# A change to a kernel

A Trainium2 kernel in Tile for eight cores. Each change is traced through the code before it is run; then its result is given, and at the end why.

## The inputs

From the reference program:

~~~python
kernel_name = 'mk_adj_ffn_d1_adj_r2_57984c'
~~~

The reference program's inputs, by name, type and shape, before any split over the cores:

~~~text
x: bfloat16 [4096, 128]
adj: bfloat16 [4096, 4096]
L0_gnn_kernel: bfloat16 [128, 128]
L0_gnn_bias: bfloat16 [128]
L0_gnn_beta: bfloat16 [4096]
L0_ffn_Wr: bfloat16 [128, 64]
L0_ffn_br: bfloat16 [64]
L0_ffn_W1: bfloat16 [64, 128, 256]
L0_ffn_b1: bfloat16 [64, 256]
L0_ffn_W2: bfloat16 [64, 256, 128]
L0_ffn_b2: bfloat16 [64, 128]
~~~

## The kernel

This version passes the check below.

~~~python
from concourse import mybir, bass
from concourse.libnrt import PhysicalAddress, get_dma_mask_from_physical, logical_to_physical_core_id
from concourse.masks import make_identity, make_upper_triangular
A = mybir.AluOpType
F = mybir.ActivationFunctionType
bf = mybir.dt.bfloat16
f32 = mybir.dt.float32
u32 = mybir.dt.uint32
C = 16
YW = 130
def input_shard_spec():
    rows = ("core_a", "core_b", "hbm")
    return {"x": (rows, None), "adj": (rows, None), "L0_gnn_beta": (rows,)}
def kernel(tc, ins, outs):
    nc = tc.nc
    out = outs[0]
    groups = [list(range(8))]
    with (
        tc.sbuf_pool(name="const", bufs=1) as cst,
        tc.sbuf_pool(name="work", bufs=1) as sb,
        tc.psum_pool(name="ps", bufs=1) as ps,
    ):
        gk = cst.tile([128, 128], bf, name="gk")
        x_lin = sb.tile([128, 4, 128], bf, name="x_lin")
        x_own = sb.tile([128, 4, 128], bf, name="x_own")
        adj = [sb.tile([128, 4096], bf, name=f"adj{t}") for t in range(2)]
        av = ins["adj"][0:256, :].rearrange("(p t) j -> p t j", t=2)
        def load_adj(q, t, h):
            q.dma_start(out=adj[t][:, h * 2048:(h + 1) * 2048], in_=av[:, t, h * 2048:(h + 1) * 2048])
        nc.scalar.dma_start(out=gk[:], in_=ins["L0_gnn_kernel"][:, :])
        nc.sync.dma_start(out=x_lin[:], in_=ins["x"].rearrange("(b p) f -> p b f", p=128))
        nc.scalar.preload_act_table_set("natural_log_exp_and_others")
        load_adj(nc.sync, 0, 0)
        nc.sync.dma_start(out=x_own[:].rearrange("p (h t) f -> p h t f", t=2), in_=ins["x"].rearrange("(h p t) f -> p h t f", h=2, t=2))
        beta_bf = cst.tile([128, 4], bf, name="beta_bf")
        nc.sync.dma_start(out=beta_bf[:].rearrange("p (h t) -> p h t", t=2), in_=ins["L0_gnn_beta"].rearrange("(h p t) -> p h t", h=2, t=2))
        wr_bf = cst.tile([128, 64], bf, name="wr_bf")
        nc.sync.dma_start(out=wr_bf[:], in_=ins["L0_ffn_Wr"][:, :])
        load_adj(nc.sync, 0, 1)
        nc.sync.dma_start(out=adj[1][:, 0:1024], in_=av[:, 1, 0:1024])
        gb = cst.tile([128, 128], bf, name="gb")
        nc.sync.dma_start(out=gb[:], in_=ins["L0_gnn_bias"][:].unsqueeze(0).to_broadcast([128, 128]))
        br_bf = cst.tile([128, 64], bf, name="br_bf")
        nc.sync.dma_start(out=br_bf[:], in_=ins["L0_ffn_br"][:].unsqueeze(0).to_broadcast([128, 64]))
        b1r = cst.tile([8, 256], bf, name="b1r")
        b2r = cst.tile([8, 128], bf, name="b2r")
        w1 = cst.tile([128, 8, 256], bf, name="w1")
        w2 = cst.tile([128, 8, 2, 128], bf, name="w2")
        sp_pid = nc.sync.partition_id()
        nc.sync.dma_start(out=b1r[:], in_=ins["L0_ffn_b1"][bass.ds(sp_pid * 8, 8), :])
        nc.sync.dma_start(out=b2r[:], in_=ins["L0_ffn_b2"][bass.ds(sp_pid * 8, 8), :])
        def load_weights():
            own8 = bass.ds(sp_pid * 8, 8)
            nc.gpsimd.memset(w1[0:1, 0, 0:1], 0.0)
            nc.gpsimd.memset(w2[0:1, 0, 0, 0:1], 0.0)
            nc.sync.dma_start(out=w1[:], in_=ins["L0_ffn_W1"][own8, :, :].rearrange("e d h -> d e h"))
            nc.sync.dma_start(out=w2[:], in_=ins["L0_ffn_W2"][own8, :, :].rearrange("e (p k) f -> p e k f", k=2))
        tailb = ps.tile([128, 4, 128], f32, name="tailb")
        turn = [0]
        own_tail = []
        def tail(w=128, b=0):
            if b == 2:
                if not own_tail:
                    own_tail.append(ps.tile([128, 4, 128], f32, name="pt", bufs=3))
                t = own_tail[0]
            else:
                t = tailb
            turn[0] += 1
            return t[:, turn[0] % 4, 0:w]
        def bank():
            return ps.tile([128, 512], f32, name="acc", bufs=2)
        warm = cst.tile([128, 128], bf, name="warm")
        idb = cst.tile([128, 128], bf, name="idb")
        eps = cst.tile([128, 1], f32, name="eps")
        cen = cst.tile([128, 128], bf, name="cen")
        idf = cst.tile([128, 128], f32, name="idf")
        tri = cst.tile([128, 128], bf, name="tri")
        iota_e = cst.tile([128, 64], f32, name="iota_e")
        iota_c = cst.tile([128, 8, C, 8], bf, name="iota_c")
        ysend = sb.tile([128, 4, YW], bf, name="ysend")
        yself = sb.tile([128, 4, YW], bf, name="yself")
        def spin(n):
            idle = bank()
            for i in range(n):
                nc.tensor.matmul(idle[:, 0:128], lhsT=warm[:], rhs=warm[:], start=True, stop=True)
        def constants():
            nc.vector.memset(warm[:], 0.0)
            make_identity(nc, idb[:])
            nc.vector.memset(eps[:], 1e-5)
            nc.vector.memset(one[:], 1.0)
            nc.vector.memset(ysend[:, :, 128:YW], 1.0)
            for h in range(2):
                nc.gpsimd.memset(ev[h][:], 0.0)
            nc.vector.memset(yself[:, :, 128:YW], 1.0)
            spin(16)
            nc.vector.tensor_scalar(cen[:], idb[:], -1.0 / 128, None, op0=A.add)
        def more_constants():
            nc.gpsimd.tensor_copy(idf[:], idb[:])
            make_upper_triangular(nc, tri[:])
            nc.gpsimd.iota(iota_c[:], [[0, 8], [1, C], [0, 8]], base=1, channel_multiplier=0, allow_small_or_imprecise_dtypes=True)
            nc.gpsimd.iota(iota_e[:], [[1, 64]], base=0, channel_multiplier=0, allow_small_or_imprecise_dtypes=True)
        def rstd_of(out_ap, var_ap):
            nc.scalar.activation(out_ap, var_ap, F.Ln, bias=eps[:, 0:1])
            nc.scalar.activation(out_ap, out_ap, F.Exp, scale=-0.5)
        yall = sb.tile([128, 8, 4 * YW], bf, name="yall")
        mk = lambda n: [sb.tile([128, 8, 2, C, 8], bf, name=f"{n}{h}") for h in range(2)]
        rx, sx, ry, sy = mk("rx"), mk("sx"), mk("ry"), mk("sy")
        ob = [sb.tile([128, 2, 128], bf, name=f"ob{h}") for h in range(2)]
        ev = [sb.tile([128, 8, 256], bf, name=f"ev{h}") for h in range(2)]
        flat = lambda t: t[:].rearrange("p r t c e -> p r (t c e)")
        xb = sb.tile([128, 4, 128], f32, name="xb")
        mv = sb.tile([128, 12, 2], f32, name="mv")
        rs = sb.tile([128, 12], f32, name="rs")
        def stats(src, k):
            st = sb.tile([128, 6], f32, name="st", bufs=4)
            nc.vector.bn_stats(st[:], src)
            nc.vector.bn_aggr(mv[:, k, :], st[:])
        kh = cst.tile([128, 128], bf, name="kh")
        kl = cst.tile([128, 128], bf, name="kl")
        wrc = cst.tile([128, 64], f32, name="wrc")
        xT = sb.tile([128, 512], bf, name="xT")
        def times_k(dst, cols, scale):
            pks = [ps.tile([128, 2, 128], f32, name="mm", bufs=2) for _ in range(2)]
            for b in range(4):
                pk = pks[b // 2][:, b % 2, :]
                nc.tensor.matmul(pk, lhsT=cols(b), rhs=kh[:], start=True, stop=False)
                nc.tensor.matmul(pk, lhsT=cols(b), rhs=kl[:], start=False, stop=True)
            for b in range(4):
                pk = pks[b // 2][:, b % 2, :]
                if b >= 2:
                    nc.scalar.activation(dst[:, b, 0:128], pk, F.Copy, scale=scale[:, b:b + 1])
                else:
                    nc.vector.tensor_scalar(dst[:, b, 0:128], pk, scale[:, b:b + 1], None, op0=A.mult)
        def four_stats(src, k):
            st = sb.tile([128, 4, 6], f32, name="st4", bufs=2)
            for b in range(4):
                nc.vector.bn_stats(st[:, b, :], src[:, b, :])
            for b in range(4):
                nc.vector.bn_aggr(mv[:, k + b, :], st[:, b, :])
        def own():
            pxT = ps.tile([128, 4, 128], bf, name="pt", bufs=3)
            pkc = tail()
            for b in range(4):
                nc.tensor.transpose(pxT[:, b, :], x_lin[:, b, :], idb[:])
            nc.tensor.matmul(pkc, lhsT=cen[:], rhs=gk[:], start=True, stop=True)
            nc.scalar.copy(xT[:], pxT[:].rearrange("p b q -> p (b q)"))
            st = sb.tile([128, 4, 6], f32, name="st4", bufs=2)
            for b in range(3):
                nc.vector.bn_stats(st[:, b, :], x_lin[:, b, :])
            nc.vector.tensor_copy(kh[:], pkc)
            nc.vector.bn_stats(st[:, 3, :], x_lin[:, 3, :])
            nc.vector.tensor_tensor(kl[:], pkc, kh[:], op=A.subtract)
            for b in range(4):
                nc.vector.bn_aggr(mv[:, b, :], st[:, b, :])
            rstd_of(rs[:, 0:4], mv[:, 0:4, 1])
            times_k(ysend, lambda b: xT[:, b * 128:(b + 1) * 128], rs[:, 0:4])
        def own_self():
            four_stats(x_own, 8)
            rstd_of(rs[:, 8:12], mv[:, 8:12, 1])
            times_k(yself, lambda b: xT[:].rearrange("f (h p t) -> f h t p", h=2, t=2)[:, b // 2, b % 2, :], rs[:, 8:12])
        beta = cst.tile([128, 4], f32, name="beta")
        br = cst.tile([128, 64], f32, name="br")
        dbeta = cst.tile([128, 4, 128], bf, name="dbeta")
        def own_rest():
            pw = tail(64)
            nc.tensor.matmul(pw, lhsT=cen[:], rhs=wr_bf[:], start=True, stop=True)
            nc.vector.tensor_copy(beta[:], beta_bf[:])
            for b in range(4):
                nc.vector.tensor_scalar(dbeta[:, b, :], idb[:], beta[:, b:b + 1], None, op0=A.mult)
            nc.vector.tensor_copy(wrc[:], pw)
            for b in range(4):
                nc.vector.tensor_tensor(xb[:, b, :], x_own[:, b, :], gb[:], op=A.add)
            nc.vector.tensor_copy(br[:], br_bf[:])
        aT = [sb.tile([128, 32, 128], bf, name=f"aT{t}") for t in range(2)]
        aT1 = sb.tile([128, 32, 256], bf, name="aTh")
        def T(b, g, dve):
            pt = ps.tile([128, 8, 128], bf, name="pt", bufs=3)
            for k in range(8):
                n = g * 8 + k
                nc.tensor.transpose(pt[:, k, :], adj[b][:, n * 128:(n + 1) * 128], idb[:])
            if dve:
                nc.vector.tensor_copy(aT[b][:, g * 8:(g + 1) * 8, :], pt[:])
            else:
                nc.scalar.copy(aT[b][:, g * 8:(g + 1) * 8, :], pt[:])
        def transposed_load(g):
            nc.sync.dma_start_transpose(aT1[:, g * 8:(g + 1) * 8, :], ins["adj"][256:512, g * 1024:(g + 1) * 1024])
        x1 = sb.tile([128, 4, 128], f32, name="x1")
        zb = sb.tile([128, 4, 128], bf, name="zb")
        sc = sb.tile([128, 4], f32, name="sc")
        S = [sb.tile([128, 8, C, 8], bf, name=f"S{b}") for b in range(4)]
        SG = [sb.tile([128, 8, C, 8], bf, name=f"SG{b}") for b in range(4)]
        m8 = sb.tile([128, 4, 8], f32, name="m8")
        lg = sb.tile([128, 4, 64], f32, name="lg")
        oh = sb.tile([128, 4, 2, 64], bf, name="oh")
        gt = sb.tile([128, 4, 64], bf, name="gt")
        gt2 = sb.tile([128, 4, 2, 64], bf, name="gt2")
        g = sb.tile([128, 3, 4], f32, name="g")
        gg = sb.tile([128, 4, 2], f32, name="gg")
        i8 = sb.tile([128, 4, 8], u32, name="i8")
        idx = sb.tile([128, 4, 2], f32, name="idx")
        one = cst.tile([128, 1], f32, name="one")
        sel = sb.tile([128, 4, 64], bf, name="sel")
        posm = sb.tile([128, 4, 64], bf, name="posm")
        accs = {}
        def Q(b, q):
            if q == 0:
                accs[b] = bank()
            pa = accs[b][:, 0:129]
            for n in range(q * 8, q * 8 + 8):
                r, c = divmod(n, 4)
                w = aT[b][:, n, :] if b < 2 else aT1[:, n, :].rearrange("p (q t) -> p t q", t=2)[:, b - 2, :]
                nc.tensor.matmul(pa, lhsT=w, rhs=yall[:, r, c * YW:c * YW + 129], start=(n == 0), stop=False)
            if q == 3:
                nc.tensor.matmul(pa, lhsT=dbeta[:, b, :], rhs=yself[:, b, 0:129], start=False, stop=True)
        def s0(b):
            pa = accs.pop(b)
            nc.vector.reciprocal(sc[:, b:b + 1], pa[:, 128:129])
            nc.vector.scalar_tensor_tensor(x1[:, b, :], pa[:, 0:128], sc[:, b:b + 1], xb[:, b, :], op0=A.mult, op1=A.add)
            stats(x1[:, b, :], 4 + b)
        def over_slots(ap):
            return ap.rearrange("p (r e) -> p r e", r=8).unsqueeze(2).to_broadcast([128, 8, C, 8])
        pls = {}
        def s1(b):
            k = 4 + b
            pz = tail(128, b)
            nc.tensor.transpose(pz, x1[:, b, :], idf[:])
            xT1 = sb.tile([128, 128], f32, name="xT1", bufs=2)
            nc.scalar.copy(xT1[:], pz)
            rstd_of(rs[:, k:k + 1], mv[:, k, 1:2])
            nc.gpsimd.tensor_scalar(zb[:, b, :], x1[:, b, :], mv[:, k, 0:1], rs[:, k:k + 1], op0=A.subtract, op1=A.mult)
            pls[b] = xT1
        def s2a(b):
            pl = tail(64, b)
            nc.tensor.matmul(pl, lhsT=pls.pop(b)[:], rhs=wrc[:], start=True, stop=True)
            pls[b] = pl
        def s2b(b):
            k = 4 + b
            nc.vector.scalar_tensor_tensor(lg[:, b, :], pls.pop(b), rs[:, k:k + 1], br[:], op0=A.mult, op1=A.add)
        def s2c(b):
            nc.vector.max(m8[:, b, :], lg[:, b, :])
        def s2d(b):
            nc.vector.tensor_scalar(sel[:, b, :], lg[:, b, :], m8[:, b, 1:2], None, op0=A.is_ge)
        def s2(b):
            s2a(b), s2b(b), s2c(b), s2d(b)
        def s3a(b):
            pr = tail(64, b)
            nc.tensor.matmul(pr, lhsT=tri[:], rhs=sel[:, b, :], start=True, stop=True)
            pls[b] = pr
        def s3b(b):
            nc.vector.tensor_tensor(posm[:, b, :], pls.pop(b), sel[:, b, :], op=A.mult)
            nc.vector.tensor_tensor(S[b][:], iota_c[:], over_slots(posm[:, b, :]), op=A.is_equal)
        def s3(b):
            s3a(b), s3b(b)
        def s4(b, on_dve=(False, False)):
            h, t = divmod(b, 2)
            for g in range(2):
                pd = bank() if b == 3 else ps.tile([128, 512], f32, name="mm", bufs=2)
                nc.tensor.matmul(pd[:], lhsT=zb[:, b, :],
                                 rhs=S[b][:, g * 4:(g + 1) * 4].rearrange("p r c e -> p (r c e)"), start=True, stop=True)
                d = sx[h][:, g * 4:(g + 1) * 4, t].rearrange("p r c e -> p r (c e)")
                if on_dve[g]:
                    nc.vector.tensor_copy(d, pd[:].rearrange("p (r f) -> p r f", r=4))
                else:
                    nc.scalar.copy(d, pd[:].rearrange("p (r f) -> p r f", r=4))
        G = [sb.tile([128, 8, 128], bf, name=f"G{b}") for b in range(4)]
        def pick(h):
            bs = slice(2 * h, 2 * h + 2)
            for b in (2 * h, 2 * h + 1):
                nc.vector.max_index(i8[:, b, :], m8[:, b, :], lg[:, b, :])
            nc.vector.tensor_copy(idx[:, bs], i8[:, bs, 0:2])
            nc.vector.tensor_tensor(
                oh[:, bs].rearrange("p t k e -> p (t k) e"),
                iota_e[:].unsqueeze(1).to_broadcast([128, 4, 64]),
                idx[:, bs].rearrange("p t k -> p (t k)").unsqueeze(2).to_broadcast([128, 4, 64]),
                op=A.is_equal,
            )
            nc.vector.tensor_tensor(g[:, 0, bs], m8[:, bs, 1], m8[:, bs, 0], op=A.subtract)
        def gates(h):
            bs = slice(2 * h, 2 * h + 2)
            nc.scalar.activation(g[:, 1, bs], g[:, 0, bs], F.Exp)
            nc.scalar.activation(g[:, 2, bs], g[:, 1, bs], F.Ln, bias=one[:, 0:1])
            nc.scalar.activation(gg[:, bs, 0], g[:, 2, bs], F.Exp, scale=-1.0)
            nc.gpsimd.tensor_tensor(gg[:, bs, 1], g[:, 1, bs], gg[:, bs, 0], op=A.mult)
            nc.gpsimd.tensor_tensor(
                gt2[:, bs].rearrange("p t k e -> p (t k) e"),
                oh[:, bs].rearrange("p t k e -> p (t k) e"),
                gg[:, bs].rearrange("p t k -> p (t k)").unsqueeze(2).to_broadcast([128, 4, 64]),
                op=A.mult,
            )
            nc.gpsimd.tensor_tensor(gt[:, bs], gt2[:, bs, 0, :], gt2[:, bs, 1, :], op=A.add)
        def gated(b, eng):
            eng.tensor_tensor(SG[b][:], S[b][:], over_slots(gt[:, b, :]), op=A.mult)
        def prep_gate(b, dve):
            pg = ps.tile([128, 8, 128], bf, name="pt", bufs=3)
            for r in range(8):
                nc.tensor.transpose(pg[:, r, :], SG[b][:, r].rearrange("p c e -> p (c e)"), idb[:])
            if dve:
                nc.vector.tensor_copy(G[b][:], pg[:])
            else:
                nc.scalar.copy(G[b][:], pg[:])
        bT = cst.tile([128, 3, 8], f32, name="bT")
        def biases():
            pb = ps.tile([128, 3, 8], bf, name="pt", bufs=3)
            for k in range(2):
                nc.tensor.transpose(pb[:, k, :], b1r[:].rearrange("e (h k) -> e k h", k=2)[:, k, :], idb[0:8, 0:8])
            nc.tensor.transpose(pb[:, 2, :], b2r[:], idb[0:8, 0:8])
            nc.vector.tensor_copy(bT[:], pb[:])
        hTs = {}
        def EA(h, e, act):
            mvg = rx[h][:, :, :, :, e].rearrange("p r t c -> p (r t c)")
            ph = ps.tile([128, 2, 256], f32, name="pt", bufs=3)
            hT = sb.tile([128, 2, 256], bf, name="hT", bufs=6)
            w1e = w1[:, e, :].rearrange("p (m k) -> p k m", k=2)
            for k in range(2):
                nc.tensor.matmul(ph[:, k, :], lhsT=w1e[:, k, :], rhs=mvg, start=True, stop=True)
            for k in range(2):
                if act:
                    nc.scalar.activation(hT[:, k, :], ph[:, k, :], F.Relu, bias=bT[:, k, e:e + 1])
                else:
                    nc.vector.tensor_scalar(hT[:, k, :], ph[:, k, :], bT[:, k, e:e + 1], 0.0, op0=A.add, op1=A.max)
            hTs[h, e] = hT
        def EB(h, e, act):
            hT = hTs.pop((h, e))
            py = (bank() if e % 2 else ps.tile([128, 512], f32, name="mm", bufs=2))[:, 0:256]
            for k in range(2):
                nc.tensor.matmul(py, lhsT=w2[:, e, k, :], rhs=hT[:, k, :], start=(k == 0), stop=(k == 1))
            d = sy[h][:, :, :, :, e].rearrange("p r t c -> p (r t c)")
            if not act:
                nc.vector.tensor_scalar(d, py, bT[:, 2, e:e + 1], None, op0=A.add)
            else:
                nc.scalar.activation(d, py, F.Identity, bias=bT[:, 2, e:e + 1])
        ybs = {}
        def CT(b, dve=None):
            h, t = divmod(b, 2)
            yb = sb.tile([128, 8, 128], bf, name="yb", bufs=2)
            for name, bufs, rr in (("pt", 3, range(0, 5)), ("mm", 2, range(5, 8))):
                py = ps.tile([128, len(rr), 128], bf, name=name, bufs=bufs)
                for j, r in enumerate(rr):
                    nc.tensor.transpose(py[:, j, :], ry[h][:, r, t].rearrange("p c e -> p (c e)"), idb[:])
                if dve if dve is not None else rr[0] == 0:
                    nc.vector.tensor_copy(yb[:, rr[0]:rr[-1] + 1, :], py[:])
                else:
                    nc.scalar.copy(yb[:, rr[0]:rr[-1] + 1, :], py[:])
            ybs[b] = yb
        def CM(b):
            h, t = divmod(b, 2)
            po = bank()[:, 0:128]
            yb = ybs.pop(b)
            for i, r in enumerate(range(8)):
                nc.tensor.matmul(po, lhsT=G[b][:, r, :], rhs=yb[:, r, :], start=(i == 0), stop=(i == 7))
            nc.vector.tensor_tensor(ob[h][:, t, :], po, x1[:, b, :], op=A.add)
        E = mybir.EngineType
        D, ACT = False, True
        def gather(cc, dst, src, s):
            inc = cc.remote_dma_broadcast_einops(dst, src, remote_sem=cc.sems[s], repeat="R p f -> S p R f")
            cc.wait_inc(cc.sems[s], inc, acquire=[dst])
        def to_first(cc, dst, src, s):
            for arm in tc.SwitchCoreId([E.Pool], n=128):
                rank = arm.logical % 8
                chip = arm.logical - rank
                phys = [logical_to_physical_core_id(chip + r, arm.node_id_4) for r in range(8)]
                masks = [get_dma_mask_from_physical(p, phys[0]) for p in phys]
                pa = PhysicalAddress.from_phys(phys[0], node_id=arm.node_id_4)
                cc.remote_dma(dst[:, rank, :], src, remote_sem=cc.sems[s], pid=pa.pnc, routing_id=pa.rid, dma_engine_mask=masks[rank])
                if rank == 0:
                    cc.wait_inc(cc.sems[s], sum(m.bit_count() for m in masks), acquire=[dst])
        def a2a(cc, dst, src, s):
            inc = cc.remote_dma_broadcast_einops(flat(dst), flat(src), remote_sem=cc.sems[s], rearrange="R p S f -> S p R f")
            cc.wait_inc(cc.sems[s], inc, acquire=[flat(dst)])
        with tc.manual_schedule(engines={E.PE, E.DVE, E.Activation, E.Pool, E.SP}):
            with tc.collective(replica_groups=groups, shared_outs=[yall[:]], sems=1) as ca:
                constants()
                own()
                gather(ca, yall[:], ysend[:].rearrange("p b f -> p (b f)"), 0)
            T(0, 0, True)
            own_self()
            T(0, 1, False)
            nc.scalar.dma_start(out=adj[1][:, 1024:2048], in_=av[:, 1, 1024:2048])
            T(0, 2, True), T(0, 3, False)
            more_constants()
            T(1, 0, True)
            own_rest()
            nc.sync.dma_start_transpose(aT[1][:, 16:32, :], av[:, 1, 2048:4096])
            for g4 in range(4):
                transposed_load(g4)
            spin(10)
            for q in range(4):
                Q(0, q)
            s0(0)
            T(1, 1, False)
            s1(0)
            Q(1, 0)
            s2(0)
            Q(1, 1)
            s3(0)
            Q(1, 2), Q(1, 3)
            s0(1)
            Q(2, 0)
            s1(1)
            Q(3, 0)
            s2(1)
            s4(0, (False, False))
            s3(1)
            biases()
            Q(2, 1), Q(3, 1)
            s4(1, (False, True))
            pick(0)
            Q(2, 2)
            with tc.collective(
                replica_groups=groups,
                shared_outs=[flat(rx[0]), flat(rx[1]), flat(ry[0]), flat(ry[1]), ev[0][:], ev[1][:]],
                sems=6,
            ) as cc:
                a2a(cc, rx[0], sx[0], 0)
                load_weights()
                Q(3, 2)
                Q(2, 3)
                s0(2)
                gates(0)
                Q(3, 3)
                s1(2)
                spin(8)
                s0(3)
                s2a(2)
                s1(3)
                spin(4)
                s2a(3)
                s2b(2), s2c(2), s2d(2), s2b(3), s2c(3), s2d(3)
                gated(0, nc.gpsimd)
                s3a(2)
                s3a(3)
                spin(4)
                EA(0, 0, ACT)
                s3b(2), s3b(3)
                s4(2, (False, True))
                s4(3, (False, True))
                EA(0, 1, ACT)
                a2a(cc, rx[1], sx[1], 1)
                gated(1, nc.gpsimd)
                EA(0, 2, D)
                EB(0, 0, ACT)
                EA(0, 3, D)
                EB(0, 1, ACT)
                pick(1)
                for e in range(4, 10):
                    if e < 8:
                        EA(0, e, e % 2 == 0)
                    if e == 6:
                        gates(1)
                    EB(0, e - 2, e % 2 == 0)
                a2a(cc, ry[0], sy[0], 2)
                gated(2, nc.gpsimd), gated(3, nc.gpsimd)
                for e in range(10):
                    if e < 8:
                        EA(1, e, e % 2 == 0)
                    if e > 1:
                        EB(1, e - 2, e % 2 == 1)
                a2a(cc, ry[1], sy[1], 3)
                prep_gate(0, True), prep_gate(1, False)
                CT(0, True)
                CT(1)
                CM(0)
                prep_gate(2, False)
                CM(1)
                ovw = out.rearrange("(r h p t) f -> h p r (t f)", r=8, h=2, t=2)
                to_first(cc, ev[0][:], ob[0][:].rearrange("p b f -> p (b f)"), 4)
                nc.sync.dma_start(out=ovw[0], in_=ev[0][:])
                prep_gate(3, True)
                CT(2), CT(3)
                CM(2), CM(3)
                to_first(cc, ev[1][:], ob[1][:].rearrange("p b f -> p (b f)"), 5)
                nc.sync.dma_start(out=ovw[1], in_=ev[1][:])
~~~

## The check

Each version is built for the chip and then run in the instruction-level simulator with its race detector on. The run must end, and the outputs must be finite and agree with the reference within bounds. A version can fail by a data race, a semaphore race, a deadlock, NaN or inf, wrong values, a read of memory that it has not written, or a refusal by the build. The simulator fills memory that was never written with NaN and refuses most reads of bytes that still belong to an earlier tile. Tile gives a tile its slot at its first write; tiles of one tag take their slots in the order in which the code first writes them, while other ready work may be reordered; a deadlock over slots is found when the kernel is built.

## Change 1, to the kernel above

~~~diff
--- before.py
+++ after.py
@@ -49,11 +49,11 @@
         sp_pid = nc.sync.partition_id()
         nc.sync.dma_start(out=b1r[:], in_=ins["L0_ffn_b1"][bass.ds(sp_pid * 8, 8), :])
         nc.sync.dma_start(out=b2r[:], in_=ins["L0_ffn_b2"][bass.ds(sp_pid * 8, 8), :])
-        def load_weights():
-            own8 = bass.ds(sp_pid * 8, 8)
-            nc.gpsimd.memset(w1[0:1, 0, 0:1], 0.0)
+        own8 = bass.ds(sp_pid * 8, 8)
+        def load_w1():
+            nc.sync.dma_start(out=w1[:], in_=ins["L0_ffn_W1"][own8, :, :].rearrange("e d h -> d e h"))
+        def load_w2():
             nc.gpsimd.memset(w2[0:1, 0, 0, 0:1], 0.0)
-            nc.sync.dma_start(out=w1[:], in_=ins["L0_ffn_W1"][own8, :, :].rearrange("e d h -> d e h"))
             nc.sync.dma_start(out=w2[:], in_=ins["L0_ffn_W2"][own8, :, :].rearrange("e (p k) f -> p e k f", k=2))
         tailb = ps.tile([128, 4, 128], f32, name="tailb")
         turn = [0]
@@ -248,7 +248,8 @@
             pls[b] = pr
         def s3b(b):
             nc.vector.tensor_tensor(posm[:, b, :], pls.pop(b), sel[:, b, :], op=A.mult)
-            nc.vector.tensor_tensor(S[b][:], iota_c[:], over_slots(posm[:, b, :]), op=A.is_equal)
+            for rr in (slice(0, 4), slice(4, 8)) if b > 1 else (slice(0, 8),):
+                nc.vector.tensor_tensor(S[b][:, rr], iota_c[:, rr], over_slots(posm[:, b, :])[:, rr], op=A.is_equal)
         def s3(b):
             s3a(b), s3b(b)
         def s4(b, on_dve=(False, False)):
@@ -290,14 +291,14 @@
             nc.gpsimd.tensor_tensor(gt[:, bs], gt2[:, bs, 0, :], gt2[:, bs, 1, :], op=A.add)
         def gated(b, eng):
             eng.tensor_tensor(SG[b][:], S[b][:], over_slots(gt[:, b, :]), op=A.mult)
-        def prep_gate(b, dve):
-            pg = ps.tile([128, 8, 128], bf, name="pt", bufs=3)
+        def prep_gate(b, eng):
+            pg = ps.tile([128, 8, 128], bf, name="tailb") if eng is nc.gpsimd else ps.tile([128, 8, 128], bf, name="pt", bufs=3)
             for r in range(8):
                 nc.tensor.transpose(pg[:, r, :], SG[b][:, r].rearrange("p c e -> p (c e)"), idb[:])
-            if dve:
-                nc.vector.tensor_copy(G[b][:], pg[:])
+            if eng is nc.scalar:
+                eng.copy(G[b][:], pg[:])
             else:
-                nc.scalar.copy(G[b][:], pg[:])
+                eng.tensor_copy(G[b][:], pg[:])
         bT = cst.tile([128, 3, 8], f32, name="bT")
         def biases():
             pb = ps.tile([128, 3, 8], bf, name="pt", bufs=3)
@@ -383,6 +384,7 @@
             nc.sync.dma_start_transpose(aT[1][:, 16:32, :], av[:, 1, 2048:4096])
             for g4 in range(4):
                 transposed_load(g4)
+            load_w1()
             spin(10)
             for q in range(4):
                 Q(0, q)
@@ -412,7 +414,7 @@
                 sems=6,
             ) as cc:
                 a2a(cc, rx[0], sx[0], 0)
-                load_weights()
+                load_w2()
                 Q(3, 2)
                 Q(2, 3)
                 s0(2)
@@ -423,49 +425,50 @@
                 s0(3)
                 s2a(2)
                 s1(3)
-                spin(4)
+                EA(0, 0, ACT)
                 s2a(3)
                 s2b(2), s2c(2), s2d(2), s2b(3), s2c(3), s2d(3)
                 gated(0, nc.gpsimd)
                 s3a(2)
                 s3a(3)
-                spin(4)
-                EA(0, 0, ACT)
+                EA(0, 1, ACT)
                 s3b(2), s3b(3)
                 s4(2, (False, True))
                 s4(3, (False, True))
-                EA(0, 1, ACT)
+                EA(0, 2, ACT)
                 a2a(cc, rx[1], sx[1], 1)
                 gated(1, nc.gpsimd)
-                EA(0, 2, D)
-                EB(0, 0, ACT)
+                EB(0, 0, D)
                 EA(0, 3, D)
                 EB(0, 1, ACT)
                 pick(1)
+                gates(1)
+                gated(2, nc.gpsimd)
                 for e in range(4, 10):
                     if e < 8:
                         EA(0, e, e % 2 == 0)
+                    EB(0, e - 2, e % 2 == 0)
                     if e == 6:
-                        gates(1)
-                    EB(0, e - 2, e % 2 == 0)
+                        prep_gate(0, nc.gpsimd)
                 a2a(cc, ry[0], sy[0], 2)
-                gated(2, nc.gpsimd), gated(3, nc.gpsimd)
+                gated(3, nc.gpsimd)
                 for e in range(10):
                     if e < 8:
                         EA(1, e, e % 2 == 0)
                     if e > 1:
                         EB(1, e - 2, e % 2 == 1)
+                    if e == 3:
+                        prep_gate(1, nc.gpsimd)
                 a2a(cc, ry[1], sy[1], 3)
-                prep_gate(0, True), prep_gate(1, False)
-                CT(0, True)
+                CT(0)
+                CM(0)
                 CT(1)
-                CM(0)
-                prep_gate(2, False)
                 CM(1)
+                prep_gate(2, nc.scalar)
+                prep_gate(3, nc.vector)
                 ovw = out.rearrange("(r h p t) f -> h p r (t f)", r=8, h=2, t=2)
                 to_first(cc, ev[0][:], ob[0][:].rearrange("p b f -> p (b f)"), 4)
                 nc.sync.dma_start(out=ovw[0], in_=ev[0][:])
-                prep_gate(3, True)
                 CT(2), CT(3)
                 CM(2), CM(3)
                 to_first(cc, ev[1][:], ob[1][:].rearrange("p b f -> p (b f)"), 5)
~~~

### Trace

1. The diff, hunk by hunk.
 - `load_weights` is split into `load_w1` (DMA into `w1`, its one-element memset gone) and `load_w2` (memset, then DMA into `w2`). `own8` moves outside.
 - `s3b`: for b > 1 the `is_equal` into `S[b]` is done in two halves of the r axis.
 - `prep_gate(b, eng)`: takes an engine. With `nc.gpsimd` the PSUM tile `pg` takes the name `tailb`, otherwise `pt`. The evacuation is `eng.copy` for scalar, else `eng.tensor_copy`.
 - `load_w1()` goes after the four transposed loads, before `spin(10)`.
 - `load_weights()` after the first `a2a` becomes `load_w2()`.
 - The expert section is reordered: two `spin(4)` go, `EA(0, 0..2)` move up, `EB(0, 0, D)`, `gates(1)` and `gated(2)` come earlier, `prep_gate(0, nc.gpsimd)` and `prep_gate(1, nc.gpsimd)` go inside the expert loops, and the closing section is reordered.

2. `w1`. Does any reader come before its write under the new name? `load_w1()` is called before `spin(10)`; the first reader is `EA(0, 0, ACT)` through `w1e = w1[:, e, :]`, much later in the code. The DMA covers `w1[:]`, shape [128, 8, 256], from eight experts of `[d, h]` rearranged to `d e h`. All bytes are written, so the lost memset of `w1[0:1, 0, 0:1]` leaves no hole. `w1` comes from `cst` with its own tag and bufs=1, so its slot belongs to no earlier tile. `own8` uses `sp_pid`, a value on `nc.sync`, and both DMAs are on `nc.sync`. Closed.

3. `w2`. `load_w2()` keeps the memset on gpsimd and then the DMA, a write after write on one tile that Tile orders. The first reader is `EB(0, 0, D)`, which follows in the code. Nothing changes for it.

4. `s3b` halves. For b = 2, `rr` is `slice(0, 4)` and then `slice(4, 8)`. `S[b][:, rr]` is [128, 4, 16, 8], `iota_c[:, rr]` is the same, and `over_slots(...)[:, rr]` slices a [128, 8, 16, 8] broadcast to [128, 4, 16, 8]. Together the two cover r = 0..7. For b = 0 and 1 one slice of 8 is the old form. The conditional in the `for` header parses as a choice between two tuples. `s4(2)` group g = 0 reads `S[b][:, 0:4]` and g = 1 reads `4:8`, both written by then. Values are unchanged.

5. `EA(0, 0, ACT)` before `s2a(3)`. Does `pt` have slots? `pt` has bufs=3. `own_tail[0]` takes a `pt` slot at its first write in `s1(2)` and keeps it until its last reader, `s3b(2)`. `EA(0, 0)` and `EA(0, 1)` take one slot each, and each is freed after its Relu pair on ScalarE. `EA(0, 2)` comes after `s4(3)`, hence after `s3b(2)`. At most three are held at a time: own_tail plus two. Each Relu needs `bT` from `biases()`, done earlier, and `rx[0]` from the exchange, whose `a2a` is issued earlier. `EA(0, 0)` on TensorE then holds back `s2a(3)` until `rx[0]` arrives; that arrival depends on `sx[0]`, produced by `s4(0)` and `s4(1)` before, so no cycle arises from it.

6. `hT` has bufs=6. `EA(0, 0..2)` hold three; `EB(0, 0)`, `EA(0, 3)`, `EB(0, 1)` follow. After `EA(0, 3)` three are held, and the loop at e = 4 adds one, then pops one. Six are never exceeded.

7. `gates(1)` before the loop reads `g[:, 0, 2:4]` and `oh[:, 2:4]`, written by `pick(1)` directly before. `gated(2, nc.gpsimd)` reads `gt[:, 2, :]`, written by gpsimd in `gates(1)`, and `S[2]`, written in `s3b(2)`. All are written under those names.

8. `prep_gate(0, nc.gpsimd)` and the slot. The tile is [128, 8, 128] bf16, 8·128·2 = 2048 bytes, one bank, and `tailb` is [128, 4, 128] f32, also 2048 bytes, bufs=1. The new tile takes the slot after the old `tailb` is released. The old one's last writer is `s3a(3)` (`tail(64, 3)` returns `tailb`, as b is not 2) and its last reader `s3b(3)`. Both stand before the loop, so the slot is freed before `prep_gate(0, ...)` at e = 6. The second such tile, in `prep_gate(1)`, waits for the first one's evacuation. No new bank is claimed: tailb 1, pt 3, acc 2, mm 2 make 8.

9. `prep_gate(0, nc.gpsimd)` and its operands. The lines that run are
 `nc.tensor.transpose(pg[:, r, :], SG[b][:, r]..., idb[:])` for r = 0..7, and then, since `eng is nc.scalar` is false,
 `eng.tensor_copy(G[b][:], pg[:])`, which is `nc.gpsimd.tensor_copy(G[0][:], pg[:])`. Can GpSimd read `pg`? `pg` is allocated from `ps`, which is `tc.psum_pool(name="ps", bufs=1)`, so the source of this copy is PSUM. The Trainium skill's PSUM page states that GpSimd has neither a read nor a write port to PSUM and that an operation there with a PSUM operand fails the back end's verifier. The engine is named explicitly, so no `nc.any` choice can move the copy to VectorE or ScalarE.

10. Is the call reached on every build? It stands under `if e == 6` in `for e in range(4, 10)`, a Python loop, so it is traced at e = 6 unconditionally. `prep_gate(1, nc.gpsimd)` under `if e == 3` in `range(10)` is a second one of the same form. In the version before, every gpsimd operation reads and writes SBUF only (among them `memset`, `iota`, `tensor_copy(idf, idb)`, `tensor_scalar` on `x1`, the gates), and the evacuations of `pg` ran on `nc.vector` or `nc.scalar`, both of which may read PSUM.

11. The remaining places, briefly. `prep_gate(2, nc.scalar)` uses `eng.copy` and `prep_gate(3, nc.vector)` uses `tensor_copy`, both legal. `CM(0)` reads `G[0]` and `ybs[0]` from `CT(0)`, and `CM(1)` reads `G[1]`; each producer stands earlier. `CT(0)` without `dve` evacuates `pt` on VectorE and `mm` on ScalarE. `yb` has bufs=2 and one is live at a time there. `EB(0, 0, D)` uses a `tensor_scalar` add with `bT[:, 2, e:e + 1]`, the existing branch. None of these shows a fault.

12. Weighing. The reordering, the halves in `s3b` and the load split close against the code. The copy of a PSUM tile on GpSimd is certain on every schedule and is an illegal operand for that engine, met when the kernel is built, before any race or value could show. The forecast is a refusal by the build at `eng.tensor_copy(G[b][:], pg[:])` with `eng` equal to `nc.gpsimd`.

Verdict before the run: the build refuses it (chance of passing: 2 in 100).

### Result

The version was refused by the build.

~~~text
ValueError: I-741 (InstTensorCopy): ins[0], tensor 'tailb_732', is in PSUM, which the Pool engine (nc.gpsimd) cannot read or write, and the compiler refuses it. Issue this instruction on nc.vector or nc.scalar, or give it a tensor in SBUF
~~~

## Trying a fix

Step 9 found this: I-741 is the `eng.tensor_copy` of `prep_gate(0, nc.gpsimd)`, and `tailb_732` is its `pg`. `prep_gate(1, nc.gpsimd)` repeats the slip. Both evacuations need VectorE or ScalarE, while the `tailb` bank and the early places can stay, so the bank choice must go by `b`.

~~~diff
--- before.py
+++ after.py
@@ -293,5 +293,5 @@
             eng.tensor_tensor(SG[b][:], S[b][:], over_slots(gt[:, b, :]), op=A.mult)
         def prep_gate(b, eng):
-            pg = ps.tile([128, 8, 128], bf, name="tailb") if eng is nc.gpsimd else ps.tile([128, 8, 128], bf, name="pt", bufs=3)
+            pg = ps.tile([128, 8, 128], bf, name="tailb") if b < 2 else ps.tile([128, 8, 128], bf, name="pt", bufs=3)
             for r in range(8):
                 nc.tensor.transpose(pg[:, r, :], SG[b][:, r].rearrange("p c e -> p (c e)"), idb[:])
@@ -450,5 +450,5 @@
                     EB(0, e - 2, e % 2 == 0)
                     if e == 6:
-                        prep_gate(0, nc.gpsimd)
+                        prep_gate(0, nc.vector)
                 a2a(cc, ry[0], sy[0], 2)
                 gated(3, nc.gpsimd)
@@ -459,5 +459,5 @@
                         EB(1, e - 2, e % 2 == 1)
                     if e == 3:
-                        prep_gate(1, nc.gpsimd)
+                        prep_gate(1, nc.scalar)
                 a2a(cc, ry[1], sy[1], 3)
                 CT(0)
~~~

Both PSUM copies now run on engines that may read PSUM. The pair keeps `tailb`, whose old tile has its last reader in `s3b(3)`, so eight banks still suffice. `SG[0]` and `SG[1]` are queued on Pool before the send of `ry[0]`, so the transposes close no cycle. What remains is a second fault in the reordered expert section that the refusal hid; none shows in the printed order. Chance of passing: 88 in 100.

The patched version passed the check.

The pass confirms that the build accepts both copies on VectorE and ScalarE and that the reused `tailb` slot holds under the check; the version was not run on a chip. The patch cures the fault and gives up only the move of these copies to Pool. "Must go by `b`" is too strong: a separate flag would also select the bank. I-741 names no call, so `prep_gate(0, nc.gpsimd)` is only likely.

## Why change 1 failed

The deciding rule is that GpSimd can neither read nor write PSUM. It comes from the message and from the Trainium skill's page on PSUM, which gives that engine no port there. Before the change the flag `dve` chose only between `nc.vector` and `nc.scalar`, both of which may read PSUM.

On a chip. The build refuses this version, so no program exists and nothing reaches a chip.

The trace in hindsight. The forecast was right. Step 9 decided it: it followed `eng` to `nc.gpsimd`, followed `pg` to the PSUM pool, and set the one against the other. Step 10 added that both calls are traced unconditionally.

Steps 9 and 10 hold. So do the recounts: 8·128·2 and 4·128·4 are both 2048 bytes, the tags take 1 + 3 + 2 + 2 = 8 banks, and `hT` holds at most three of its six slots.

The refusal itself tests only step 9. The `tailb` reuse of step 8, the earlier `load_w1()` and the split `s3b` stand in the patched version. Its pass agrees with those readings under the check, but no run tested any of them alone.

To carry over. When a helper takes the engine as an argument, follow each new value to every operand. An instruction that reads or writes a PSUM tile, such as a copy out of a matmul or transpose tile, must never be given to GpSimd; such a copy may go to VectorE or ScalarE.
